# A change to a kernel

A Trainium2 kernel in raw Bass. Each change is traced through the code before it is run; then its result is given, and at the end why.

## The inputs

From the reference program:

~~~python
kernel_name = 'mk_lm_tower_d1_tok_ids768_r4_b79e98'
~~~

The reference program's inputs, by name, type and shape:

~~~text
x: int32 [2, 1024]
L0_tok_link_ids: int32 [8]
L0_tok_wte: float32 [50257, 192]
L0_tok_gamma: float32 [192]
L0_tok_beta: float32 [192]
L0_tok_W_proj: float32 [512, 192]
L0_tok_W_val: float32 [512, 192]
L0_tok_W_out: float32 [192, 512]
L0_tok_value_traces: float32 [8, 64, 64]
L0_attn_W_qkv: float32 [192, 576]
L0_attn_b_qkv: float32 [576]
L0_attn_W_proj: float32 [192, 192]
L0_attn_b_proj: float32 [192]
L0_attn_W_gp: float32 [192, 49]
L0_attn_alpha: float32 []
L0_ffn_phi: float32 [64, 16, 192]
L0_ffn_ln_g: float32 [64, 192]
L0_ffn_ln_b: float32 [64, 192]
L0_ffn_w1: float32 [64, 192, 384]
L0_ffn_b1: float32 [64, 384]
L0_ffn_w2: float32 [64, 384, 192]
L0_ffn_b2: float32 [64, 192]
~~~

## The kernel

This version passes the check below. Parts that the changes do not touch are left out, as marked.

~~~python
from contextlib import ExitStack
import concourse.bass as bass
from concourse import mybir
F32 = mybir.dt.float32
F32R = mybir.dt.float32r
I32 = mybir.dt.int32
ALU = mybir.AluOpType
ACT = mybir.ActivationFunctionType
AX = mybir.AxisListType.X
P = 128
def build(nc, a, out):
    NB, S = a["x"].shape
    D = a["L0_tok_wte"].shape[1]
    HD = a["L0_tok_W_proj"].shape[0]
    HEADS, DT, _ = a["L0_tok_value_traces"].shape
    G = a["L0_attn_W_gp"].shape[1]
    NE, NP, _ = a["L0_ffn_phi"].shape
    HID = a["L0_ffn_w1"].shape[2]
    NL = a["L0_tok_link_ids"].shape[0]
    DB = D - P
    Q = 64
    KT = S // P
    NT = NB * KT
    C = S // Q
    SLOTS = C + 1
    HP = HD // P
    PC = P + 3 * DB + 2
    CB1, CB2 = P, P + 2 * DB
    W2N = D + G + 1
    NS = NE * NP
    ST = NS // P
    EPT = P // NP
    GE = 4
    NG = NE // GE
    DH = D // 2
    HC = HID // P
    SCALE = float(D) ** -0.5
    TRACE_LR, TRACE_DECAY, ERASE_LR = 0.1, 0.99, 1.0
# ... lines 39 to 42 left out
    moe_in = ExitStack()
    def sb(name, shape, dt=F32, where=None):
        return (where or ctx).enter_context(nc.sbuf_tensor(name, shape, dt))
    def sem(name):
        return ctx.enter_context(nc.semaphore(name))
    with ctx:
        ident = sb("ident", [P, P])
        res = sb("res", [P, NT, D])
# ... lines 51 to 53 left out
        lnT = sb("lnT", [DH, 4, NE])
        st6 = sb("st6", [P, NT, 6])
        mv = sb("mv", [P, NT, 2])
        ve = sb("ve", [P, NT])
        rstd = sb("rstd", [P, NT])
        nmr = sb("nmr", [P, NT])
        mhalf = sb("mhalf", [P, 32])
# ... lines 61 to 97 left out
        XH = sb("XH", [P, 2, NB * SLOTS * Q], F32R, front)
        XL = sb("XL", [P, 2, NB * SLOTS * Q], F32R, front)
# ... lines 100 to 154 left out
        ec = sb("ec", [P, NT, NS])
        rsC = sb("rsC", [P, NT])
        riC = sb("riC", [P, NT])
        nmC = sb("nmC", [P, NT])
        nmD = sb("nmD", [P, NB * ST])
        csD = sb("csD", [P, NB * ST])
        ciD = sb("ciD", [P, NB * ST])
        xsT = sb("xsT", [DH + 1, 2, NE, NB, NP])
        xs = sb("xs", [P, 2, D])
# ... lines 164 to 166 left out
        ls = sb("ls", [P, KT, NS], where=moe_in)
        dt_ = sb("dt_", [P, S], where=moe_in)
        ds = sb("ds", [P, KT, P], where=moe_in)
        x2 = sb("x2", [P, NT, D], where=moe_in)
        x2t = sb("x2t", [P, 2, P + 2 * DB], where=moe_in)
        X2H = sb("X2H", [P, 2, 2, P], F32R, moe_in)
        X2L = sb("X2L", [P, 2, 2, P], F32R, moe_in)
        moe_in.close()
        RING = 3
# ... lines 176 to 184 left out
        ys_dram = nc.dram_tensor("ys_dram", [NG, P, D], F32, kind="Internal").ap()
        ps = ctx.enter_context(nc.psum_tensor("ps", [P, 8, 512], F32))
        def bank(k, n=1):
            return ps[:, k:k + n, :].rearrange("p k c -> p (k c)")
        names = """in_ids in_tok in_mix in_attn in_phi barrier
# ... lines 190 to 200 left out
            f_stats f_rstd  x2t_ready x2T_filled x2h_ready x2l_ready l_filled  lmax_ready c_exp
            dT_filled dmax_ready d_exp d_filled d_copied_a d_copied_v xs_filled xs_sum xs_scaled xs_stats xs_rstd xs_norm xsT_filled
            xsT_ready xsT_ones
# ... lines 204 to 210 left out
        ENGINES = 5
        def meet(eng, n):
            eng.drain().then_inc(m["barrier"], 1)
            eng.wait_ge(m["barrier"], ENGINES * n)
        block = ctx.enter_context(nc.Block())
        SETUP = ["wpA", "wpB1", "wpB2", "wqT", "wkT", "wvT3", "kA", "kB1", "kB2", "vA", "vB1", "vB2",
                 "wvA", "wvB", "woA", "woB", "bpA", "bpB", "nA", "nB1", "nB2"]
        at = {n: k for k, n in enumerate(SETUP)}
        def setup_bank(name):
            return bank(6 + at[name] % 2)
        @block.sync
        def _(sp):
# ... lines 223 to 225 left out
            sp.dma_start(ids[P - 1:P, C:C + 2], x_rows[P - 1:P, 0:2]).then_inc(m["in_ids"], 16)
            sp.dma_start(ident[:], a["c_ident"]).then_inc(m["in_ids"], 16)
            sp.dma_start(links[:], a["L0_tok_link_ids"].unsqueeze(0).broadcast_to([P, NL])).then_inc(m["in_tok"], 16)
            sp.dma_start(valid[:], a["c_valid"]).then_inc(m["in_tok"], 16)
            sp.dma_start(gam[:], a["L0_tok_gamma"].unsqueeze(0).broadcast_to([P, D])).then_inc(m["in_tok"], 16)
# ... lines 231 to 289 left out
        def _(pool):
            pc = [0]
            def link(ins):
                pc[0] += 1
                ins.then_inc(m["p_chain"], 1)
                pool.wait_ge(m["p_chain"], pc[0])
            nc.gpsimd.memset(ones[:], 1.0).then_inc(m["ones_ready"], 1)
            link(nc.gpsimd.memset(mhalf[:], -0.5))
            pool.wait_ge(m["idx_ready"], 1)
            for i in range(NB * (KT + 1)):
                nc.gpsimd.indirect_dma_start(
                    tok[:, i, :], None, a["L0_tok_wte"], bass.IndirectOffsetOnAxis(ap=idx[:, i:i + 1], axis=0)
                ).then_inc(gathered[i], 16)
            nc.gpsimd.memset(XL[DB:P, 1, :].bitcast(F32), 1.0).then_inc(m["xl_ones"], 1)
            pool.wait_ge(m["xl_ones"], 1)
            nc.gpsimd.memset(X1L[DB:P, 1, :].bitcast(F32), 1.0).then_inc(m["xl_ones"], 1)
            pool.wait_ge(m["xl_ones"], 2)
            def rsqrt(i, eps):
                link(nc.gpsimd.tensor_scalar(ve[:, i:i + 1], mv[:, i, 1:2], eps, None, ALU.add))
                return nc.gpsimd.tensor_tensor(rstd[:, i:i + 1], ve[:, i:i + 1], mhalf[:, 0:1], ALU.pow)
            def head_factors(i):
                pool.wait_ge(m["q_normed"], i + 1)
                link(nc.gpsimd.tensor_scalar(fac[:, i, :], ss[:, i, :], 1e-16, None, ALU.max))
                link(nc.gpsimd.tensor_tensor(fac[:, i, :], fac[:, i, :], mhalf[:, 0:HEADS], ALU.pow))
                nc.gpsimd.tensor_scalar(fac[:, i, :], fac[:, i, :], mask[:, i:i + 1], None, ALU.mult).then_inc(m["q_fac"], 1)
            pool.wait_ge(m["mask_ready"], 1)
            for s in range(NT + 4):
                if s < NT:
                    pool.wait_ge(m["front_stats"], s + 1)
                    link(rsqrt(s, 1e-5))
                    nc.gpsimd.tensor_scalar(rm[:, s:s + 1], rstd[:, s:s + 1], mask[:, s:s + 1], None,
                                            ALU.mult).then_inc(m["front_rstd"], 1)
                if 3 <= s < NT + 3:
                    head_factors(s - 3)
            def ln_factors(i, eps, done):
                link(rsqrt(i, eps))
                nc.gpsimd.tensor_scalar(nmr[:, i:i + 1], mv[:, i, 0:1], rstd[:, i:i + 1], -1.0,
                                        ALU.mult, ALU.mult).then_inc(done, 1)
            for i in range(NT):
                pool.wait_ge(m["h_stats"], i + 1)
                ln_factors(i, 1e-5, m["h_rstd"])
            meet(pool, 1)
            nc.gpsimd.memset(gw[:], 0.0).then_inc(m["half_ready"], 1)
            pool.wait_ge(m["ph_summed"], 1)
            link(nc.gpsimd.tensor_scalar(prs[:], pss[:], 1e-6, None, ALU.add))
            nc.gpsimd.tensor_tensor(prs[:].rearrange("p c k -> p (c k)"), prs[:].rearrange("p c k -> p (c k)"),
                                    mhalf[:, 0:2 * NP], ALU.pow).then_inc(m["ph_rsqrt"], 1)
            meet(pool, 2)
            nc.gpsimd.memset(xsT[DH:DH + 1, 1, :, :, :], 1.0).then_inc(m["xsT_ones"], 1)
            pool.wait_ge(m["xsT_ones"], 1)
            for b in range(NB):
                for k in range(KT):
                    i = b * KT + k
                    pool.wait_ge(m["f_stats"], i + 1)
                    ln_factors(i, 1e-5, m["f_rstd"])
                for t in range(ST):
                    pool.wait_ge(m["xs_stats"], b * ST + t + 1)
                    ln_factors(b * ST + t, 1e-5, m["xs_rstd"])
            meet(pool, 3)
        @block.tensor
        def _(pe):
            mm = nc.tensor.matmul
            def fill(name):
                k = at[name]
                if k >= 2:
                    pe.wait_ge(m["setup_taken"], k - 1)
                return setup_bank(name)
            def filled(ins):
                ins.then_inc(m["setup_filled"], 1)
            def permute(dst, src, n):
                for b in range(NB):
                    for jj in range(2):
                        last = mm(dst[jj * Q:(jj + 1) * Q, b * n:(b + 1) * n], ident[:, b * Q:(b + 1) * Q],
                                  src[:, jj:2 * n:2], start=True, stop=True)
                return last
            def product(dst, xH, xL, wAh, wAl, wB1, wB2):
                mm(dst, xH(0, P), wAh, start=True, stop=False)
                mm(dst, xH(0, P), wAl, start=False, stop=False)
                mm(dst, xL(0, P), wAh, start=False, stop=False)
                mm(dst, xH(1, P), wB1, start=False, stop=False)
                return mm(dst, xL(1, DB + 2), wB2, start=False, stop=True)
# ... lines 371 to 417 left out
            def slots(b, s):
                lo = (b * SLOTS + s) * Q
                return slice(lo, lo + P)
            gram = bank(4)[:, 0:HP * DT].rearrange("p (t c) -> p t c", t=HP)
            cpr = bank(5)
            def tok_T(i):
                pe.wait_ge(m["xh_ready"], i + 1)
                if i >= 2:
                    pe.wait_ge(m["xl_ready"], i - 1)
                d = bank(i % 2)
                nc.tensor.transpose(d[:, 0:P], xh[:, i % 3, 0:P], ident[:])
                nc.tensor.transpose(d[:, P:2 * P], xh[:, i % 3, P:P + 2 * DB], ident[:]).then_inc(m["xT_filled"], 1)
            def cprime(i):
                b, k = divmod(i, KT)
                nxt = b * (KT + 1) + k + 1
                pe.wait_ge(gathered[nxt], 16)
                mm(cpr[:, 0:D], xm[:, i % 3, 0:P], tok[:, nxt, :], start=(i == 0), stop=False, skip_group_check=True)
                mm(cpr[0:DB + 1, 256:256 + D], xm[:, i % 3, P:D + 1], tok[:, nxt, :], start=False, stop=False,
                   skip_group_check=True).then_inc(m["cprime_done"], 1)
            def q_proj(i):
                b, k = divmod(i, KT)
                pe.wait_ge(m["xl_ready"], i + 1)
                if i >= 2:
                    pe.wait_ge(m["qe_ready"], i - 1)
                c = slots(b, 2 * k + 1)
                product(bank(2 + i % 2), lambda h, n: XH[0:n, h, c], lambda h, n: XL[0:n, h, c],
                        wpAh[:], wpAl[:], wpB1[:], wpB2[:]).then_inc(m["q_filled"], 1)
            def grams(i):
                pe.wait_ge(m["qe_ready"], i + 1)
                for h in range(HEADS):
                    t, r = divmod(h, 2)
                    q = qe[:, i % 2, h * DT:(h + 1) * DT]
                    last = mm(gram[r * DT:(r + 1) * DT, t, :], q, q, start=(i == 0 and t == 0), stop=False,
                              skip_group_check=True)
                last.then_inc(m["gram_done"], 1)
# ... lines 453 to 501 left out
            def x1_T(i):
                pe.wait_ge(m["x1_ready"], i + 1)
                if i >= 2:
                    pe.wait_ge(m["x1l_ready"], i - 1)
                d = bank(3 + i % 2)
                nc.tensor.transpose(d[:, 0:P], x1t[:, i % 3, 0:P], ident[:])
                nc.tensor.transpose(d[:, P:2 * P], x1t[:, i % 3, P:P + 2 * DB], ident[:]).then_inc(m["x1T_filled"], 1)
            def value_proj(i):
                pe.wait_ge(m["x1l_ready"], i + 1)
                if i >= 2:
                    pe.wait_ge(m["pr_taken"], i - 1)
                c = slice(i * P, (i + 1) * P)
                product(bank(5 + i % 2)[:, 0:W2N], lambda h, n: X1H[0:n, h, c], lambda h, n: X1L[0:n, h, c],
                        vAh[:], vAl[:], vB1[:], vB2[:]).then_inc(m["pr_filled"], 1)
# ... lines 516 to 623 left out
            def x2_T(i):
                pe.wait_ge(m["x2t_ready"], i + 1)
                if i >= 2:
                    pe.wait_ge(m["x2l_ready"], i - 1)
                d = bank(6 + i % 2)
                nc.tensor.transpose(d[:, 0:P], x2t[:, i % 2, 0:P], ident[:])
                nc.tensor.transpose(d[:, P:2 * P], x2t[:, i % 2, P:P + 2 * DB], ident[:]).then_inc(m["x2T_filled"], 1)
            def logits(i):
                pe.wait_ge(m["x2l_ready"], i + 1)
                if i >= 2:
                    pe.wait_ge(m["c_exp"], i - 1)
                for hf in range(2):
                    d = bank(2 * (i % 2) + hf)
                    c = slice(hf * 512, (hf + 1) * 512)
                    xHt, xLt = X2H[:, i % 2], X2L[:, i % 2]
                    mm(d, xHt[:, 0, :], phAh[:, c], start=True, stop=False)
                    mm(d, xHt[:, 0, :], phAl[:, c], start=False, stop=False)
                    mm(d, xLt[:, 0, :], phAh[:, c], start=False, stop=False)
                    mm(d, xHt[:, 1, :], phB[:, c], start=False, stop=False)
                    last = mm(d, xLt[0:DB, 1, :], phB[0:DB, c], start=False, stop=True)
                last.then_inc(m["l_filled"], 1)
            def logits_T(j):
                b, t = divmod(j, ST)
                if t >= 2:
                    pe.wait_ge(m["d_exp"], j - 1)
                for k in range(KT):
                    last = nc.tensor.transpose(bank(2 * (t % 2) + k // 4)[:, (k % 4) * P:(k % 4 + 1) * P],
                                               ls[:, k, t * P:(t + 1) * P], ident[:])
                last.then_inc(m["dT_filled"], 1)
            def dispatch_T(j):
                b, t = divmod(j, ST)
                pe.wait_ge(m["d_exp"], j + 1)
                if j >= 1:
                    pe.wait_ge(m["d_copied_a"], j)
                    pe.wait_ge(m["d_copied_v"], j)
                for k in range(KT):
                    last = nc.tensor.transpose(bank(4 + k // 4)[:, (k % 4) * P:(k % 4 + 1) * P],
                                               dt_[:, k * P:(k + 1) * P], ident[:])
                    if k % 4 == 3:
                        last.then_inc(m["d_filled"], 1)
            def dispatch(j):
                b, t = divmod(j, ST)
                if j >= 1:
                    pe.wait_ge(m["xs_scaled"], j)
                for k in range(KT):
                    if k == 0:
                        pe.wait_ge(m["d_copied_a"], j + 1)
                    if k == KT // 2:
                        pe.wait_ge(m["d_copied_v"], j + 1)
                    last = mm(bank(6)[:, 0:D], ds[:, k, :], x2[:, b * KT + k, :], start=(k == 0), stop=(k == KT - 1))
                last.then_inc(m["xs_filled"], 1)
            def xs_T(j):
                pe.wait_ge(m["xs_norm"], j + 1)
                if j >= 1:
                    pe.wait_ge(m["xsT_ready"], j)
                d = bank(7)
                nc.tensor.transpose(d[0:DH, 0:P], xs[:, j % 2, 0:DH], ident[:])
                nc.tensor.transpose(d[0:DH, P:2 * P], xs[:, j % 2, DH:D], ident[:]).then_inc(m["xsT_filled"], 1)
            for b in range(NB):
                if b:
                    pe.wait_ge(m["xsT_ready"], b * ST)
                    pe.wait_ge(m["xs_scaled"], b * ST)
                for s in range(KT + 1):
                    if s < KT:
                        x2_T(b * KT + s)
                    if s >= 1:
                        logits(b * KT + s - 1)
                pe.wait_ge(m["c_exp"], (b + 1) * KT)
                pe.wait_ge(m["lmax_ready"], (b + 1) * KT)
                for s in range(ST + 2):
                    j = b * ST + s
                    if 1 <= s < ST + 1:
                        dispatch_T(j - 1)
                    if s < ST:
                        logits_T(j)
                    if 1 <= s < ST + 1:
                        dispatch(j - 1)
                    if s >= 2:
                        xs_T(j - 2)
            meet(pe, 3)
            def hidden(g):
                r = g % RING
                pe.wait_ge(w_loaded[r], 16 * (3 + GE) * (g // RING + 1))
                if g >= 1:
                    pe.wait_ge(m["hid_gelu"], g)
                for half in range(2):
                    n = DH + half
                    for j in range(GE):
                        last = mm(bank(0)[32 * j:32 * j + 32, 0:HID],
                                  xsT[0:n, half, GE * g + j, :, :].rearrange("d b s -> d (b s)"),
                                  w1r[r][0:n, j, half, :], start=(half == 0), stop=(half == 1),
                                  tile_position=(0, 32 * j))
                last.then_inc(m["hid_filled"], 1)
            def hidden_T(g):
                pe.wait_ge(m["hid_gelu"], g + 1)
                if g >= 1:
                    pe.wait_ge(m["hT_ready"], g)
                for c in range(HC):
                    last = nc.tensor.transpose(bank(1)[:, c * P:(c + 1) * P], hs[:, g % 2, c * P:(c + 1) * P], ident[:])
                last.then_inc(m["hT_filled"], 1)
# ... lines 724 to 751 left out
            LAG = 4
# ... lines 753 to 764 left out
        def _(act):
            sc = nc.scalar
            ac = [0]
            def link(ins):
                ac[0] += 1
                ins.then_inc(m["a_chain"], 1)
                act.wait_ge(m["a_chain"], ac[0])
# ... lines 772 to 830 left out
            def group_weights(i):
                act.wait_ge(m["gw_filled"], i + 1)
                if i >= 1:
                    act.wait_ge(m["z_ready"], i)
                sc.copy(gws[:], bank(2, 2)).then_inc(m["gw_copied"], 1)
            def exps(i):
                act.wait_ge(m["norm_ready"], i + 1)
                sc.activation(zz[:, i % 2, :], zz[:, i % 2, :], ACT.Exp, bias=nmx[:, i:i + 1],
                              accum_out=rsum[:, i:i + 1]).then_inc(m["e_ready"], 1)
            def turn(i):
                act.wait_ge(m["et_filled"], 2 * i + 1)
                if i >= 1:
                    act.wait_ge(m["o_filled"], i)
                sc.copy(et[:, 0:KT // 2, :].rearrange("p k c -> p (k c)"), bank(4)).then_inc(m["et_copied_a"], 1)
            for s in range(NT + 1):
                if s >= 1:
# ... lines 847 to 851 left out
            def x2_tile(i):
                act.wait_ge(m["f_rstd"], i + 1)
                if i >= 2:
                    act.wait_ge(m["x2T_filled"], i - 1)
                sc.activation(x2[:, i, :], res[:, i, :], ACT.Identity, bias=nmr[:, i:i + 1], scale=rstd[:, i:i + 1])
                sc.activation(x2t[:, i % 2, 0:D], res[:, i, :], ACT.Identity, bias=nmr[:, i:i + 1], scale=rstd[:, i:i + 1])
                sc.activation(x2t[:, i % 2, D:D + DB], res[:, i, P:D], ACT.Identity, bias=nmr[:, i:i + 1],
                              scale=rstd[:, i:i + 1]).then_inc(m["x2t_ready"], 1)
            def x2_hi(i):
                act.wait_ge(m["x2T_filled"], i + 1)
                if i >= 2:
                    act.wait_ge(m["l_filled"], i - 1)
                sc.copy(X2H[:, i % 2, :, :], bank(6 + i % 2)[:, 0:2 * P].rearrange("p (h c) -> p h c", h=2)
                        ).then_inc(m["x2h_ready"], 1)
            def c_exps(i):
                act.wait_ge(m["lmax_ready"], i + 1)
                sc.activation(ec[:, i, :], bank(2 * (i % 2), 2), ACT.Exp, bias=nmC[:, i:i + 1],
                              accum_out=rsC[:, i:i + 1]).then_inc(m["c_exp"], 1)
            for b in range(NB):
                for s in range(KT + 2):
                    if s < KT:
                        x2_tile(b * KT + s)
                    if 1 <= s < KT + 1:
                        x2_hi(b * KT + s - 1)
                    if s >= 2:
                        c_exps(b * KT + s - 2)
                for s in range(ST + 2):
                    j = b * ST + s
                    if s < ST:
                        act.wait_ge(m["dmax_ready"], j + 1)
                        if s >= 1:
                            act.wait_ge(m["d_filled"], 2 * j)
                        sc.activation(dt_[:], bank(2 * (s % 2), 2), ACT.Exp, bias=nmD[:, j:j + 1],
                                      accum_out=csD[:, j:j + 1]).then_inc(m["d_exp"], 1)
                        act.wait_ge(m["d_filled"], 2 * j + 1)
                        if j >= 1:
                            act.wait_ge(m["xs_filled"], j)
                        sc.copy(ds[:, 0:KT // 2, :].rearrange("p k c -> p (k c)"), bank(4)).then_inc(m["d_copied_a"], 1)
                    if 1 <= s < ST + 1:
                        q = j - 1
                        act.wait_ge(m["xs_filled"], q + 1)
                        act.wait_ge(m["xs_sum"], q + 1)
                        if q >= 2:
                            act.wait_ge(m["xsT_filled"], q - 1)
                        sc.activation(xs[:, q % 2, :], bank(6)[:, 0:D], ACT.Copy, scale=ciD[:, q:q + 1]
                                      ).then_inc(m["xs_scaled"], 1)
            meet(act, 3)
            def gelus(g):
                act.wait_ge(m["hid_filled"], g + 1)
                if g >= 2:
                    act.wait_ge(m["hT_filled"], g - 1)
                sc.activation(hs[:, g % 2, :], bank(0)[:, 0:HID], ACT.Gelu).then_inc(m["hid_gelu"], 1)
            def c_turn(u):
                act.wait_ge(m["cT_filled"], u + 1)
                if u >= 2:
                    act.wait_ge(m["yp_filled"], KT * (u - 1))
                sc.copy(ct[:, u % 2].rearrange("p k c -> p (k c)"), bank(3, 2)).then_inc(m["cT_copied"], 1)
            LAG = 4
            for s in range(NG + LAG):
# ... lines 911 to 915 left out
        def _(dve):
            v = nc.vector
            vc = [0]
            def link(ins):
                vc[0] += 1
                ins.then_inc(m["v_chain"], 1)
                dve.wait_ge(m["v_chain"], vc[0])
            def bc(ap, shape):
                return ap.broadcast_to(shape)
# ... lines 925 to 949 left out
            def take(name):
                dve.wait_ge(m["setup_filled"], at[name] + 1)
                return setup_bank(name)
            def taken(ins):
                ins.then_inc(m["setup_taken"], 1)
            def f(ap):
                return ap.bitcast(F32)
# ... lines 957 to 992 left out
            def stats(i):
                t = (i // KT) * (KT + 1) + i % KT
                dve.wait_ge(gathered[t], 16)
                link(v.bn_stats(st6[:, i, :], tok[:, t, :]))
                v.bn_aggr(mv[:, i, :], st6[:, i, :]).then_inc(m["front_stats"], 1)
# ... lines 998 to 1022 left out
            def norms(i):
                dve.wait_ge(m["q_squared"], i + 1)
                v.tensor_reduce(ss[:, i, :], sq[:, i % 2, :].rearrange("p (h c) -> p h c", h=HEADS), AX,
                                ALU.add).then_inc(m["q_normed"], 1)
            def erase_q(i):
                dve.wait_ge(m["q_fac"], i + 1)
                if i >= 2:
                    dve.wait_ge(m["gram_done"], i - 1)
                v.tensor_tensor(qe[:, i % 2, :].rearrange("p (h c) -> p h c", h=HEADS),
                                bank(2 + i % 2).rearrange("p (h c) -> p h c", h=HEADS),
                                bc(fac[:, i, :].unsqueeze(2), [P, HEADS, DT]), ALU.mult).then_inc(m["qe_ready"], 1)
# ... lines 1034 to 1138 left out
            def turn(i):
                dve.wait_ge(m["et_filled"], 2 * i + 2)
                if i >= 1:
                    dve.wait_ge(m["o_filled"], i)
                v.tensor_copy(et[:, KT // 2:KT, :].rearrange("p k c -> p (k c)"), bank(5)).then_inc(m["et_copied_v"], 1)
            def weight(i):
                dve.wait_ge(m["e_ready"], i + 1)
                link(v.reciprocal(rinv[:, i:i + 1], rsum[:, i:i + 1]))
                link(v.tensor_scalar(cn[:, i:i + 1], rinv[:, i:i + 1], aw[:, 3:4], None, ALU.mult))
            def finish(i):
                d = bank(6 + i % 2)
                dve.wait_ge(m["o_filled"], i + 1)
                link(v.tensor_tensor(res[:, i, :], d[:, 256:256 + D], res[:, i, :], ALU.add))
                v.scalar_tensor_tensor(res[:, i, :], d[:, 0:D], cn[:, i:i + 1], res[:, i, :], ALU.mult,
                                       ALU.add).then_inc(m["o_taken"], 1)
            for s in range(NT + 1):
                if s >= 1:
# ... lines 1156 to 1163 left out
            def f_stats(i):
                link(v.bn_stats(st6[:, i, :], res[:, i, :]))
                v.bn_aggr(mv[:, i, :], st6[:, i, :]).then_inc(m["f_stats"], 1)
            def x2_lo(i):
                dve.wait_ge(m["x2h_ready"], i + 1)
                d = bank(6 + i % 2)
                if i >= 2:
                    dve.wait_ge(m["l_filled"], i - 1)
                v.tensor_tensor(X2L[:, i % 2, 0, :], d[:, 0:P], f(X2H[:, i % 2, 0, :]), ALU.subtract)
                v.tensor_tensor(X2L[0:DB, i % 2, 1, :], d[0:DB, P:2 * P], f(X2H[0:DB, i % 2, 1, :]), ALU.subtract
                                ).then_inc(m["x2l_ready"], 1)
            def l_tile(i):
                b, k = divmod(i, KT)
                dve.wait_ge(m["l_filled"], i + 1)
                if b and k == 0:
                    dve.wait_ge(m["dT_filled"], ST * b)
                d = bank(2 * (i % 2), 2)
                link(v.tensor_reduce(nmC[:, i:i + 1], d, AX, ALU.max, negate=True))
                v.tensor_copy(ls[:, k, :], d).then_inc(m["lmax_ready"], 1)
            for b in range(NB):
                for s in range(KT + 2):
                    if s < KT:
                        if b:
                            dve.wait_ge(m["xs_norm"], ST)
                        f_stats(b * KT + s)
                    if 1 <= s < KT + 1:
                        x2_lo(b * KT + s - 1)
                    if s >= 2:
                        l_tile(b * KT + s - 2)
                for s in range(ST + 2):
                    j = b * ST + s
                    if s < ST:
                        dve.wait_ge(m["dT_filled"], j + 1)
                        v.tensor_reduce(nmD[:, j:j + 1], bank(2 * (s % 2), 2), AX, ALU.max, negate=True
                                        ).then_inc(m["dmax_ready"], 1)
                        dve.wait_ge(m["d_filled"], 2 * j + 2)
                        if j >= 1:
                            dve.wait_ge(m["xs_filled"], j)
                        v.tensor_copy(ds[:, KT // 2:KT, :].rearrange("p k c -> p (k c)"), bank(5)).then_inc(m["d_copied_v"], 1)
                    if 1 <= s < ST + 1:
                        q = j - 1
                        dve.wait_ge(m["d_exp"], q + 1)
                        v.reciprocal(ciD[:, q:q + 1], csD[:, q:q + 1]).then_inc(m["xs_sum"], 1)
                        dve.wait_ge(m["xs_scaled"], q + 1)
                        link(v.bn_stats(st6[:, q, :], xs[:, q % 2, :]))
                        v.bn_aggr(mv[:, q, :], st6[:, q, :]).then_inc(m["xs_stats"], 1)
                        dve.wait_ge(m["xs_rstd"], q + 1)
                        v.tensor_scalar(xs[:, q % 2, :], xs[:, q % 2, :], rstd[:, q:q + 1], nmr[:, q:q + 1], ALU.mult,
                                        ALU.add).then_inc(m["xs_norm"], 1)
                    if s >= 2:
                        q = j - 2
                        bq_, t = divmod(q, ST)
                        dve.wait_ge(m["xsT_filled"], q + 1)
                        for half in range(2):
                            e = slice(EPT * t, EPT * (t + 1))
                            dst = xsT[0:DH, half, e, bq_, :]
                            src = bank(7)[0:DH, half * P:(half + 1) * P].rearrange("d (e s) -> d e s", s=NP)
                            link(v.tensor_tensor(dst, src, bc(lnT[:, half, e].unsqueeze(2), [DH, EPT, NP]), ALU.mult))
                            last = v.tensor_tensor(dst, dst, bc(lnT[:, 2 + half, e].unsqueeze(2), [DH, EPT, NP]), ALU.add)
                        last.then_inc(m["xsT_ready"], 1)
            v.reciprocal(riC[:], rsC[:])
            meet(dve, 3)
            def h_turn(g):
                dve.wait_ge(m["hT_filled"], g + 1)
                if g >= 2:
                    dve.wait_ge(m["y_filled"], g - 1)
                v.tensor_copy(hT[:, g % 2].rearrange("p c r -> p (c r)"), bank(1)[:, 0:HC * P]).then_inc(m["hT_ready"], 1)
            def y_bias(g):
                dve.wait_ge(m["y_filled"], g + 1)
                if g >= 2:
                    dve.wait_ge(ys_stored[g % 2], 16 * (g // 2))
                v.tensor_tensor(ysb[:, g % 2, :], bank(2)[:, 0:D], b2r[g % RING][:], ALU.add).then_inc(m["y_ready"], 1)
            def add_up(u):
                t, b = divmod(u, NB)
# ... lines 1238 to 1244 left out
            LAG = 4
# ... lines 1246 to 1252 left out
INPUTS = ["x", "L0_tok_link_ids", "L0_tok_wte", "L0_tok_gamma", "L0_tok_beta", "L0_tok_W_proj", "L0_tok_W_val",
# ... lines 1254 to 1256 left out
def kernel(**inputs):
# ... lines 1258 to 1269 left out
    for n, v in data.items():
        arrays[f"in_{n}"] = v
        args[n] = nc.dram_tensor(f"in_{n}", v.shape, mybir.dt.from_np(v.dtype), kind="ExternalInput").ap()
    out = nc.dram_tensor("out", [nb, s, d], F32, kind="ExternalOutput").ap()
# ... lines 1274 to 1277 left out
~~~

## The check

Each version is built for the chip and then run in the instruction-level simulator with its race detector on. The run must end, and the outputs must be finite and agree with the reference within bounds. A version can fail by a data race, a semaphore race, a deadlock, NaN or inf, wrong values, a read of memory that it has not written, or a refusal by the build. The simulator fills memory that was never written with NaN and refuses most reads of bytes that still belong to an earlier tile.

## Change 1, to the kernel above

~~~diff
--- before.py
+++ after.py
@@ -156,21 +156,21 @@
         rsC = sb("rsC", [P, NT])
         riC = sb("riC", [P, NT])
         nmC = sb("nmC", [P, NT])
-        nmD = sb("nmD", [P, NB * ST])
-        csD = sb("csD", [P, NB * ST])
-        ciD = sb("ciD", [P, NB * ST])
         xsT = sb("xsT", [DH + 1, 2, NE, NB, NP])
-        xs = sb("xs", [P, 2, D])
         w1r = [sb("w1r0", [DH + 1, GE, 2, HID])]
         w2r = [sb("w2r0", [P, GE, HC, D])]
         b2r = [sb("b2r0", [P, D])]
         ls = sb("ls", [P, KT, NS], where=moe_in)
-        dt_ = sb("dt_", [P, S], where=moe_in)
-        ds = sb("ds", [P, KT, P], where=moe_in)
-        x2 = sb("x2", [P, NT, D], where=moe_in)
-        x2t = sb("x2t", [P, 2, P + 2 * DB], where=moe_in)
+        top = sb("top", [P, NS], where=moe_in)
+        ctop = sb("ctop", [P, NS], where=moe_in)
+        x2 = sb("x2", [P, NT, 1 + P + 2 * DB], where=moe_in)
         X2H = sb("X2H", [P, 2, 2, P], F32R, moe_in)
         X2L = sb("X2L", [P, 2, 2, P], F32R, moe_in)
+        xs = sb("xs", [P, ST, D], where=moe_in)
+        ci = sb("ci", [P, NB, ST], where=moe_in)
+        xst6 = sb("xst6", [P, ST, 6], where=moe_in)
+        xmv = sb("xmv", [P, ST, 2], where=moe_in)
+        xve = sb("xve", [P, ST], where=moe_in)
         moe_in.close()
         RING = 3
         for r in range(1, RING):
@@ -198,9 +198,9 @@
             u_filled u_taken qp_filled qph_taken qpl_taken  alpha_exp
             s_filled gw_filled gw_copied z_ready e_ready et_filled et_copied_a et_copied_v o_filled o_taken
             norm_ready  ph_filled ph_copied ph_squared ph_summed ph_rsqrt ph_scaled ph_hi  ln_filled ln_taken
-            f_stats f_rstd  x2t_ready x2T_filled x2h_ready x2l_ready l_filled  lmax_ready c_exp
-            dT_filled dmax_ready d_exp d_filled d_copied_a d_copied_v xs_filled xs_sum xs_scaled xs_stats xs_rstd xs_norm xsT_filled
-            xsT_ready xsT_ones
+            f_stats f_rstd x2_ready x2t_ready x2T_filled x2h_ready x2l_ready l_filled l_copied lmax_ready c_exp
+            top_ready ctop_ready d_shifted d_exp dispatched xs_taken xs_ready xs_stats xs_rstd xs_norm xsT_filled
+            xsT_ready xsT_ones x2l_ones
             hid_filled hid_gelu hT_filled hT_ready y_filled y_ready cT_filled cT_copied
             yp_filled yp_taken   stored""".split()
         m = {n: sem(n) for n in names}
@@ -213,6 +213,8 @@
             eng.drain().then_inc(m["barrier"], 1)
             eng.wait_ge(m["barrier"], ENGINES * n)
         block = ctx.enter_context(nc.Block())
+        def logit_bank(i):
+            return 4 if i < KT and i % 2 else 0
         SETUP = ["wpA", "wpB1", "wpB2", "wqT", "wkT", "wvT3", "kA", "kB1", "kB2", "vA", "vB1", "vB2",
                  "wvA", "wvB", "woA", "woB", "bpA", "bpB", "nA", "nB1", "nB2"]
         at = {n: k for k, n in enumerate(SETUP)}
@@ -334,17 +336,32 @@
             link(nc.gpsimd.tensor_scalar(prs[:], pss[:], 1e-6, None, ALU.add))
             nc.gpsimd.tensor_tensor(prs[:].rearrange("p c k -> p (c k)"), prs[:].rearrange("p c k -> p (c k)"),
                                     mhalf[:, 0:2 * NP], ALU.pow).then_inc(m["ph_rsqrt"], 1)
+            for i in range(NT):
+                pool.wait_ge(m["f_stats"], i + 1)
+                ln_factors(i, 1e-5, m["f_rstd"])
             meet(pool, 2)
             nc.gpsimd.memset(xsT[DH:DH + 1, 1, :, :, :], 1.0).then_inc(m["xsT_ones"], 1)
             pool.wait_ge(m["xsT_ones"], 1)
+            for i in range(NT):
+                pool.wait_ge(m["x2_ready"], i + 1)
+                nc.gpsimd.tensor_copy(x2[:, i, 1 + D:1 + D + DB], x2[:, i, 1 + P:1 + D]).then_inc(m["x2t_ready"], 1)
+            def all_tokens_top(b):
+                pool.wait_ge(m["x2t_ready"], NT)
+                pool.wait_ge(m["top_ready"], KT * (b + 1))
+                if b:
+                    pool.wait_ge(m["d_shifted"], KT * b)
+                nc.gpsimd.partition_all_reduce(ctop[:], top[:], P, bass.bass_isa.ReduceOp.max).then_inc(m["ctop_ready"], 1)
+                pool.wait_ge(m["ctop_ready"], b + 1)
+            def xs_factors(b):
+                pool.wait_ge(m["xs_stats"], b + 1)
+                link(nc.gpsimd.tensor_scalar(xve[:], xmv[:, :, 1], 1e-5, None, ALU.add))
+                nc.gpsimd.tensor_tensor(xve[:], xve[:], mhalf[:, 0:ST], ALU.pow).then_inc(m["xs_rstd"], 1)
+            all_tokens_top(0)
+            for k in range(KT):
+                nc.gpsimd.tensor_tensor(ls[:, k, :], ls[:, k, :], ctop[:], ALU.subtract).then_inc(m["d_shifted"], 1)
+            all_tokens_top(1)
             for b in range(NB):
-                for k in range(KT):
-                    i = b * KT + k
-                    pool.wait_ge(m["f_stats"], i + 1)
-                    ln_factors(i, 1e-5, m["f_rstd"])
-                for t in range(ST):
-                    pool.wait_ge(m["xs_stats"], b * ST + t + 1)
-                    ln_factors(b * ST + t, 1e-5, m["xs_rstd"])
+                xs_factors(b)
             meet(pool, 3)
         @block.tensor
         def _(pe):
@@ -625,15 +642,18 @@
                 pe.wait_ge(m["x2t_ready"], i + 1)
                 if i >= 2:
                     pe.wait_ge(m["x2l_ready"], i - 1)
-                d = bank(6 + i % 2)
-                nc.tensor.transpose(d[:, 0:P], x2t[:, i % 2, 0:P], ident[:])
-                nc.tensor.transpose(d[:, P:2 * P], x2t[:, i % 2, P:P + 2 * DB], ident[:]).then_inc(m["x2T_filled"], 1)
+                d = bank(2 + i % 2)
+                nc.tensor.transpose(d[:, 0:P], x2[:, i, 1:1 + P], ident[:])
+                nc.tensor.transpose(d[:, P:2 * P], x2[:, i, 1 + P:1 + P + 2 * DB], ident[:]).then_inc(m["x2T_filled"], 1)
             def logits(i):
                 pe.wait_ge(m["x2l_ready"], i + 1)
-                if i >= 2:
-                    pe.wait_ge(m["c_exp"], i - 1)
+                if i >= 1:
+                    n = i if i > KT else i - 1
+                    if n:
+                        pe.wait_ge(m["c_exp"], n)
+                        pe.wait_ge(m["l_copied"], n)
                 for hf in range(2):
-                    d = bank(2 * (i % 2) + hf)
+                    d = bank(logit_bank(i) + hf)
                     c = slice(hf * 512, (hf + 1) * 512)
                     xHt, xLt = X2H[:, i % 2], X2L[:, i % 2]
                     mm(d, xHt[:, 0, :], phAh[:, c], start=True, stop=False)
@@ -642,64 +662,46 @@
                     mm(d, xHt[:, 1, :], phB[:, c], start=False, stop=False)
                     last = mm(d, xLt[0:DB, 1, :], phB[0:DB, c], start=False, stop=True)
                 last.then_inc(m["l_filled"], 1)
-            def logits_T(j):
-                b, t = divmod(j, ST)
-                if t >= 2:
-                    pe.wait_ge(m["d_exp"], j - 1)
-                for k in range(KT):
-                    last = nc.tensor.transpose(bank(2 * (t % 2) + k // 4)[:, (k % 4) * P:(k % 4 + 1) * P],
-                                               ls[:, k, t * P:(t + 1) * P], ident[:])
-                last.then_inc(m["dT_filled"], 1)
-            def dispatch_T(j):
-                b, t = divmod(j, ST)
-                pe.wait_ge(m["d_exp"], j + 1)
-                if j >= 1:
-                    pe.wait_ge(m["d_copied_a"], j)
-                    pe.wait_ge(m["d_copied_v"], j)
-                for k in range(KT):
-                    last = nc.tensor.transpose(bank(4 + k // 4)[:, (k % 4) * P:(k % 4 + 1) * P],
-                                               dt_[:, k * P:(k + 1) * P], ident[:])
-                    if k % 4 == 3:
-                        last.then_inc(m["d_filled"], 1)
-            def dispatch(j):
-                b, t = divmod(j, ST)
-                if j >= 1:
-                    pe.wait_ge(m["xs_scaled"], j)
-                for k in range(KT):
-                    if k == 0:
-                        pe.wait_ge(m["d_copied_a"], j + 1)
-                    if k == KT // 2:
-                        pe.wait_ge(m["d_copied_v"], j + 1)
-                    last = mm(bank(6)[:, 0:D], ds[:, k, :], x2[:, b * KT + k, :], start=(k == 0), stop=(k == KT - 1))
-                last.then_inc(m["xs_filled"], 1)
-            def xs_T(j):
-                pe.wait_ge(m["xs_norm"], j + 1)
-                if j >= 1:
-                    pe.wait_ge(m["xsT_ready"], j)
-                d = bank(7)
-                nc.tensor.transpose(d[0:DH, 0:P], xs[:, j % 2, 0:DH], ident[:])
-                nc.tensor.transpose(d[0:DH, P:2 * P], xs[:, j % 2, DH:D], ident[:]).then_inc(m["xsT_filled"], 1)
-            for b in range(NB):
+            def dispatch(b, k):
+                i = b * KT + k
+                pe.wait_ge(m["d_exp"], i + 1)
+                if k == 0:
+                    if b:
+                        pe.wait_ge(m["xs_taken"], b)
+                    else:
+                        pe.wait_ge(m["c_exp"], KT)
+                        pe.wait_ge(m["l_copied"], KT)
+                for t in range(ST):
+                    d = bank(4 + t // 2)[:, (t % 2) * 256:(t % 2) * 256 + 1 + D]
+                    last = mm(d, ls[:, k, t * P:(t + 1) * P], x2[:, i, 0:1 + D], start=(k == 0 and t % 2 == 0),
+                              stop=(k == KT - 1), skip_group_check=True)
+                last.then_inc(m["dispatched"], 1)
+            def xs_T(b):
+                pe.wait_ge(m["xs_norm"], b + 1)
                 if b:
-                    pe.wait_ge(m["xsT_ready"], b * ST)
-                    pe.wait_ge(m["xs_scaled"], b * ST)
-                for s in range(KT + 1):
-                    if s < KT:
-                        x2_T(b * KT + s)
-                    if s >= 1:
-                        logits(b * KT + s - 1)
-                pe.wait_ge(m["c_exp"], (b + 1) * KT)
-                pe.wait_ge(m["lmax_ready"], (b + 1) * KT)
-                for s in range(ST + 2):
-                    j = b * ST + s
-                    if 1 <= s < ST + 1:
-                        dispatch_T(j - 1)
-                    if s < ST:
-                        logits_T(j)
-                    if 1 <= s < ST + 1:
-                        dispatch(j - 1)
-                    if s >= 2:
-                        xs_T(j - 2)
+                    pe.wait_ge(m["xsT_ready"], b)
+                for half in range(2):
+                    for t in range(ST):
+                        last = nc.tensor.transpose(bank(2 * half + t // 4)[0:DH, (t % 4) * P:(t % 4 + 1) * P],
+                                                   xs[:, t, half * DH:(half + 1) * DH], ident[:])
+                last.then_inc(m["xsT_filled"], 1)
+            pe.wait_ge(m["x2l_ones"], 1)
+            for s in range(KT + 1):
+                x2_T(s)
+                if s >= 1:
+                    logits(s - 1)
+            logits(KT)
+            dispatch(0, 0)
+            for s in range(1, KT):
+                x2_T(KT + s)
+                dispatch(0, s)
+                logits(KT + s)
+            pe.wait_ge(m["c_exp"], NT)
+            pe.wait_ge(m["l_copied"], NT)
+            xs_T(0)
+            for k in range(KT):
+                dispatch(1, k)
+            xs_T(1)
             meet(pe, 3)
             def hidden(g):
                 r = g % RING
@@ -851,50 +853,48 @@
             meet(act, 2)
             def x2_tile(i):
                 act.wait_ge(m["f_rstd"], i + 1)
-                if i >= 2:
-                    act.wait_ge(m["x2T_filled"], i - 1)
-                sc.activation(x2[:, i, :], res[:, i, :], ACT.Identity, bias=nmr[:, i:i + 1], scale=rstd[:, i:i + 1])
-                sc.activation(x2t[:, i % 2, 0:D], res[:, i, :], ACT.Identity, bias=nmr[:, i:i + 1], scale=rstd[:, i:i + 1])
-                sc.activation(x2t[:, i % 2, D:D + DB], res[:, i, P:D], ACT.Identity, bias=nmr[:, i:i + 1],
-                              scale=rstd[:, i:i + 1]).then_inc(m["x2t_ready"], 1)
+                sc.activation(x2[:, i, 1:1 + D], res[:, i, :], ACT.Identity, bias=nmr[:, i:i + 1], scale=rstd[:, i:i + 1]
+                              ).then_inc(m["x2_ready"], 1)
             def x2_hi(i):
                 act.wait_ge(m["x2T_filled"], i + 1)
                 if i >= 2:
                     act.wait_ge(m["l_filled"], i - 1)
-                sc.copy(X2H[:, i % 2, :, :], bank(6 + i % 2)[:, 0:2 * P].rearrange("p (h c) -> p h c", h=2)
+                sc.copy(X2H[:, i % 2, :, :], bank(2 + i % 2)[:, 0:2 * P].rearrange("p (h c) -> p h c", h=2)
                         ).then_inc(m["x2h_ready"], 1)
             def c_exps(i):
                 act.wait_ge(m["lmax_ready"], i + 1)
-                sc.activation(ec[:, i, :], bank(2 * (i % 2), 2), ACT.Exp, bias=nmC[:, i:i + 1],
+                sc.activation(ec[:, i, :], bank(logit_bank(i), 2), ACT.Exp, bias=nmC[:, i:i + 1],
                               accum_out=rsC[:, i:i + 1]).then_inc(m["c_exp"], 1)
-            for b in range(NB):
-                for s in range(KT + 2):
-                    if s < KT:
-                        x2_tile(b * KT + s)
-                    if 1 <= s < KT + 1:
-                        x2_hi(b * KT + s - 1)
-                    if s >= 2:
-                        c_exps(b * KT + s - 2)
-                for s in range(ST + 2):
-                    j = b * ST + s
-                    if s < ST:
-                        act.wait_ge(m["dmax_ready"], j + 1)
-                        if s >= 1:
-                            act.wait_ge(m["d_filled"], 2 * j)
-                        sc.activation(dt_[:], bank(2 * (s % 2), 2), ACT.Exp, bias=nmD[:, j:j + 1],
-                                      accum_out=csD[:, j:j + 1]).then_inc(m["d_exp"], 1)
-                        act.wait_ge(m["d_filled"], 2 * j + 1)
-                        if j >= 1:
-                            act.wait_ge(m["xs_filled"], j)
-                        sc.copy(ds[:, 0:KT // 2, :].rearrange("p k c -> p (k c)"), bank(4)).then_inc(m["d_copied_a"], 1)
-                    if 1 <= s < ST + 1:
-                        q = j - 1
-                        act.wait_ge(m["xs_filled"], q + 1)
-                        act.wait_ge(m["xs_sum"], q + 1)
-                        if q >= 2:
-                            act.wait_ge(m["xsT_filled"], q - 1)
-                        sc.activation(xs[:, q % 2, :], bank(6)[:, 0:D], ACT.Copy, scale=ciD[:, q:q + 1]
-                                      ).then_inc(m["xs_scaled"], 1)
+            def l_copy(i):
+                b, k = divmod(i, KT)
+                act.wait_ge(m["l_filled"], i + 1)
+                if b:
+                    act.wait_ge(m["dispatched"], i - KT + 1)
+                sc.copy(ls[:, k, :], bank(logit_bank(i), 2)).then_inc(m["l_copied"], 1)
+            def d_exps(b, k):
+                i = b * KT + k
+                act.wait_ge(m["d_shifted"], i + 1)
+                sc.activation(ls[:, k, :], ls[:, k, :], ACT.Exp).then_inc(m["d_exp"], 1)
+            for s in range(KT + 2):
+                if s < KT:
+                    x2_tile(s)
+                if 1 <= s < KT + 1:
+                    x2_hi(s - 1)
+                if s >= 2:
+                    l_copy(s - 2)
+                    c_exps(s - 2)
+                if s < KT:
+                    x2_tile(KT + s)
+            x2_hi(KT)
+            d_exps(0, 0)
+            for s in range(KT):
+                if s + 1 < KT:
+                    x2_hi(KT + s + 1)
+                    d_exps(0, s + 1)
+                c_exps(KT + s)
+                l_copy(KT + s)
+            for k in range(KT):
+                d_exps(1, k)
             meet(act, 3)
             def gelus(g):
                 act.wait_ge(m["hid_filled"], g + 1)
@@ -1151,6 +1151,9 @@
                 link(v.tensor_tensor(res[:, i, :], d[:, 256:256 + D], res[:, i, :], ALU.add))
                 v.scalar_tensor_tensor(res[:, i, :], d[:, 0:D], cn[:, i:i + 1], res[:, i, :], ALU.mult,
                                        ALU.add).then_inc(m["o_taken"], 1)
+                dve.wait_ge(m["o_taken"], i + 1)
+                link(v.bn_stats(st6[:, i, :], res[:, i, :]))
+                v.bn_aggr(mv[:, i, :], st6[:, i, :]).then_inc(m["f_stats"], 1)
             for s in range(NT + 1):
                 if s >= 1:
                     weight(s - 1)
@@ -1161,66 +1164,76 @@
                     finish(s - 1)
             meet(dve, 2)
             v.memset(f(X2L[DB:P, :, 1, :]), 1.0)
-            def f_stats(i):
-                link(v.bn_stats(st6[:, i, :], res[:, i, :]))
-                v.bn_aggr(mv[:, i, :], st6[:, i, :]).then_inc(m["f_stats"], 1)
+            v.memset(x2[:, :, 0:1], 1.0).then_inc(m["x2l_ones"], 1)
             def x2_lo(i):
                 dve.wait_ge(m["x2h_ready"], i + 1)
-                d = bank(6 + i % 2)
+                d = bank(2 + i % 2)
                 if i >= 2:
                     dve.wait_ge(m["l_filled"], i - 1)
                 v.tensor_tensor(X2L[:, i % 2, 0, :], d[:, 0:P], f(X2H[:, i % 2, 0, :]), ALU.subtract)
                 v.tensor_tensor(X2L[0:DB, i % 2, 1, :], d[0:DB, P:2 * P], f(X2H[0:DB, i % 2, 1, :]), ALU.subtract
                                 ).then_inc(m["x2l_ready"], 1)
-            def l_tile(i):
+            def l_max(i):
+                dve.wait_ge(m["l_filled"], i + 1)
+                v.tensor_reduce(nmC[:, i:i + 1], bank(logit_bank(i), 2), AX, ALU.max, negate=True
+                                ).then_inc(m["lmax_ready"], 1)
+            def l_top(i):
                 b, k = divmod(i, KT)
-                dve.wait_ge(m["l_filled"], i + 1)
-                if b and k == 0:
-                    dve.wait_ge(m["dT_filled"], ST * b)
-                d = bank(2 * (i % 2), 2)
-                link(v.tensor_reduce(nmC[:, i:i + 1], d, AX, ALU.max, negate=True))
-                v.tensor_copy(ls[:, k, :], d).then_inc(m["lmax_ready"], 1)
-            for b in range(NB):
-                for s in range(KT + 2):
-                    if s < KT:
-                        if b:
-                            dve.wait_ge(m["xs_norm"], ST)
-                        f_stats(b * KT + s)
-                    if 1 <= s < KT + 1:
-                        x2_lo(b * KT + s - 1)
-                    if s >= 2:
-                        l_tile(b * KT + s - 2)
-                for s in range(ST + 2):
-                    j = b * ST + s
-                    if s < ST:
-                        dve.wait_ge(m["dT_filled"], j + 1)
-                        v.tensor_reduce(nmD[:, j:j + 1], bank(2 * (s % 2), 2), AX, ALU.max, negate=True
-                                        ).then_inc(m["dmax_ready"], 1)
-                        dve.wait_ge(m["d_filled"], 2 * j + 2)
-                        if j >= 1:
-                            dve.wait_ge(m["xs_filled"], j)
-                        v.tensor_copy(ds[:, KT // 2:KT, :].rearrange("p k c -> p (k c)"), bank(5)).then_inc(m["d_copied_v"], 1)
-                    if 1 <= s < ST + 1:
-                        q = j - 1
-                        dve.wait_ge(m["d_exp"], q + 1)
-                        v.reciprocal(ciD[:, q:q + 1], csD[:, q:q + 1]).then_inc(m["xs_sum"], 1)
-                        dve.wait_ge(m["xs_scaled"], q + 1)
-                        link(v.bn_stats(st6[:, q, :], xs[:, q % 2, :]))
-                        v.bn_aggr(mv[:, q, :], st6[:, q, :]).then_inc(m["xs_stats"], 1)
-                        dve.wait_ge(m["xs_rstd"], q + 1)
-                        v.tensor_scalar(xs[:, q % 2, :], xs[:, q % 2, :], rstd[:, q:q + 1], nmr[:, q:q + 1], ALU.mult,
-                                        ALU.add).then_inc(m["xs_norm"], 1)
-                    if s >= 2:
-                        q = j - 2
-                        bq_, t = divmod(q, ST)
-                        dve.wait_ge(m["xsT_filled"], q + 1)
-                        for half in range(2):
-                            e = slice(EPT * t, EPT * (t + 1))
-                            dst = xsT[0:DH, half, e, bq_, :]
-                            src = bank(7)[0:DH, half * P:(half + 1) * P].rearrange("d (e s) -> d e s", s=NP)
-                            link(v.tensor_tensor(dst, src, bc(lnT[:, half, e].unsqueeze(2), [DH, EPT, NP]), ALU.mult))
-                            last = v.tensor_tensor(dst, dst, bc(lnT[:, 2 + half, e].unsqueeze(2), [DH, EPT, NP]), ALU.add)
-                        last.then_inc(m["xsT_ready"], 1)
+                dve.wait_ge(m["l_copied"], i + 1)
+                if k == 0:
+                    if b:
+                        dve.wait_ge(m["ctop_ready"], b)
+                    v.tensor_copy(top[:], ls[:, 0, :]).then_inc(m["top_ready"], 1)
+                else:
+                    dve.wait_ge(m["top_ready"], i)
+                    v.tensor_tensor(top[:], top[:], ls[:, k, :], ALU.max).then_inc(m["top_ready"], 1)
+            def xs_tiles(b):
+                acc = bank(4, 4).rearrange("p (t c) -> p t c", c=256)
+                dve.wait_ge(m["dispatched"], KT * (b + 1))
+                if b:
+                    dve.wait_ge(m["xsT_filled"], b)
+                link(v.reciprocal(ci[:, b, :], acc[:, :, 0]))
+                v.tensor_tensor(xs[:], acc[:, :, 1:1 + D], bc(ci[:, b, :].unsqueeze(2), [P, ST, D]), ALU.mult
+                                ).then_inc(m["xs_taken"], 1)
+                dve.wait_ge(m["xs_taken"], b + 1)
+                for t in range(ST):
+                    last = v.bn_stats(xst6[:, t, :], xs[:, t, :])
+                link(last)
+                for t in range(ST):
+                    last = v.bn_aggr(xmv[:, t, :], xst6[:, t, :])
+                last.then_inc(m["xs_stats"], 1)
+                dve.wait_ge(m["xs_rstd"], b + 1)
+                for t in range(ST):
+                    last = v.tensor_scalar(xs[:, t, :], xs[:, t, :], xmv[:, t, 0:1], xve[:, t:t + 1], ALU.subtract, ALU.mult)
+                last.then_inc(m["xs_norm"], 1)
+            def xsT_tiles(b):
+                dve.wait_ge(m["xsT_filled"], b + 1)
+                for half in range(2):
+                    dst = xsT[0:DH, half, :, b, :]
+                    src = bank(2 * half, 2)[0:DH, :].rearrange("d (e s) -> d e s", s=NP)
+                    link(v.tensor_tensor(dst, src, bc(lnT[:, half, :].unsqueeze(2), [DH, NE, NP]), ALU.mult))
+                    last = v.tensor_tensor(dst, dst, bc(lnT[:, 2 + half, :].unsqueeze(2), [DH, NE, NP]), ALU.add)
+                last.then_inc(m["xsT_ready"], 1)
+            for s in range(KT + 2):
+                if 1 <= s < KT + 1:
+                    x2_lo(s - 1)
+                if s >= 2:
+                    l_max(s - 2)
+                    l_top(s - 2)
+            x2_lo(KT)
+            for s in range(KT):
+                l_max(KT + s)
+                if s + 1 < KT:
+                    x2_lo(KT + s + 1)
+                l_top(KT + s)
+            xs_tiles(0)
+            dve.wait_ge(m["ctop_ready"], 2)
+            for k in range(KT):
+                v.tensor_tensor(ls[:, k, :], ls[:, k, :], ctop[:], ALU.subtract).then_inc(m["d_shifted"], 1)
+                if k == 0:
+                    xsT_tiles(0)
+            xs_tiles(1)
+            xsT_tiles(1)
             v.reciprocal(riC[:], rsC[:])
             meet(dve, 3)
             def h_turn(g):
~~~

### Trace

1. Hunks in order.
 - Buffers: `nmD`, `csD`, `ciD`, `dt_`, `ds`, `x2t` and the old `xs` go. `top`, `ctop`, `ci`, `xst6`, `xmv`, `xve` and an `xs` of [P, ST, D] come. `x2` widens to 1+P+2*DB.
 - Semaphores: `x2_ready`, `l_copied`, `top_ready`, `ctop_ready`, `d_shifted`, `dispatched`, `xs_taken`, `x2l_ones` are new. `logit_bank(i)` picks bank 4 or 0.
 - Pool: LN factors move before `meet(pool, 2)`. New are the `x2` tail copies, two all-reduces into `ctop`, the shifts of `ls`, and `xs_factors`.
 - PE: `x2_T` uses banks 2 and 3, `logits` uses banks 0-1 and 4-5, `dispatch` accumulates in banks 4-7, `xs_T` uses banks 0-3.
 - ACT: one write of `x2` per tile, `l_copy`, `d_exps`, and a new interleaved order.
 - DVE: stats move into `finish`; new are the ones column, `l_max`, `l_top`, `xs_tiles`, `xsT_tiles`.

2. Sizes. The logits fill two 512-column banks, so NS = 1024 and ST = 8. The old `dt_` of width S took two banks, so S = 1024 and KT = 8. Both `all_tokens_top(0)` and `(1)` imply NB = 2, so NT = 16. The full-height X2H copy of a 2*DB-row transpose gives DB = 64, D = 192, DH = 96. The `x2` row is 257 floats: column 0 is the one, 1..192 the data, and 193..256 the duplicate tail.

3. Who writes each `x2` range first? Column 0 comes from `v.memset(x2[:, :, 0:1], 1.0)` with `x2l_ones`, on which PE waits. Data comes from ACT `x2_tile`. The tail comes from Pool, reading `x2[:, i, 1 + P:1 + D]` and writing 193..256. The ranges cover the row, with no gap and no overlap.

4. Moved statistics. `finish(i)` now waits `o_taken >= i + 1` before bn_stats reads `res[:, i, :]`, and a link sits between bn_stats and bn_aggr. Pool waits `f_stats >= i + 1` before reading `mv`. The previous Pool reads of `mv` precede `meet(pool, 1)`. Any reader of `rstd` or `nmr` in the omitted attention lines is not visible. In the printed lines the write of `res` is followed by an ordered read.

5. Dispatch in PSUM. t = 0..7 lands in banks 4,4,5,5,6,6,7,7 at columns 0 and 256, width 193. `start=(k == 0 and t % 2 == 0)` clears the bank's bits once; the odd t then finds clear bits and overwrites. That agrees with the Trainium skill's page "PSUM — Partial Sum Buffer", which allows `first_mm` only on the first matmul in a bank when groups use disjoint columns. `bank(4, 4)` viewed at c=256 gives eight accumulators, and the sum is column 0 of each.

6. Do banks 4-7 collide with logits? For i = 7 `logit_bank` is 4, for i = 8 it is 0. `dispatch(0, 0)` waits `c_exp >= 8` and `l_copied >= 8`, so banks 4-5 are released. `logits(8)` has n = 7, which covers tile 6 in bank 0; `logits(9)` has n = 9, which covers tile 8 in bank 0. `xs_T(0)` waits `c_exp`, `l_copied` >= 16, then writes 0-3. X2 transposes in 2-3 are read out before `x2l_ready`, which the last logits already awaited.

7. `top`, `ctop` and `ls`. The first reduce waits `top_ready >= 8`. DVE overwrites `top` for tile 8 only after `ctop_ready >= 1`. The second waits `top_ready >= 16` and `d_shifted >= 8`. DVE's shifts begin after `ctop_ready >= 2`, so Pool's eight increments of `d_shifted` precede DVE's eight. `l_copy(8)` waits `dispatched >= 1`, when PE has read `ls[:, 0]`. `ls[:, k]` is exponentiated only after its shift. The reduce call's exact signature is not settled by printed lines.

8. Does the interleave deadlock? PE issues x2_T(8), logits(7), logits(8), dispatch(0,0). ACT issues x2_hi(8) and d_exps(0,0), which needs Pool's shift, which needs top tiles 0..7 from DVE. DVE reaches l_top(7) before x2_lo(8). Next PE issues x2_T(9) and dispatch(0,1); ACT has x2_hi(9), d_exps(0,1), c_exps(8), l_copy(8). Each wait points to earlier work, and the last trip, x2_hi(15) with d_exps(0,7), has the same form. No cycle is found.

9. The count `x2_ready` remains. Pool waits
 `pool.wait_ge(m["x2_ready"], i + 1)` and reads tile i. This is right only if ACT issues tiles in order 0, 1, 2. The ACT loop has `x2_tile(s)` at the top and `x2_tile(KT + s)` at the bottom of the same trip. By hand:
 - s = 0: tile 0 (count 1), tile 8 (count 2).
 - s = 1: tile 1 (3), x2_hi(0), tile 9 (4).
 - s = 2: tile 2 (5), x2_hi(1), l_copy(0), c_exps(0), tile 10 (6).
 - s = 7: tile 7 (15), tile 15 (16).

10. Is tile 1 covered by another wait on Pool? At i = 1 Pool waits for count 2, met by tiles 0 and 8. It then issues `tensor_copy(x2[:, 1, 193:257], x2[:, 1, 129:193])` while ACT writes `x2[:, 1, 1:193]`. Before it Pool waits only on `xsT_ones` and on `x2_ready` 1. `f_rstd` orders Pool's factors before ACT, the wrong direction. Nothing orders the write before the read.

11. Does it worsen at i = 2? Count 3 means tiles 0, 8, 1. ACT's tile 2 follows x2_hi(0) and tile 9, so Pool can read a tile not yet written. At i = 7 count 8 means tiles 0..3 and 8..11, with tile 7 four trips away. At i = 8 count 9 includes tile 8, and at i = 15 count 16 includes all; the second half closes. PE inherits the gap: x2_T(1) waits `x2t_ready >= 2`, which follows only tiles 0 and 8, yet reads `x2[:, 1, 1:129]` from ACT.

12. Remaining places. `xs_tiles(1)` waits `xsT_filled >= 1` before overwriting `xs`; `xs_factors` uses its own `xve` with a link; `xs_T(1)` waits `xsT_ready >= 1`. These close.

13. Weighing. The finding at steps 9-11 depends on no omitted line. The copy of tile 1 and ACT's write of tile 1 are unordered on every schedule, and this is the earliest faulty access in the phase. Unwritten or stale bytes, perhaps NaN, could follow for tiles 2 to 7, but the unordered pair comes first, so a race detector should name it. The forecast is a data race on `x2` between ACT and Pool, with the matching ACT to PE pair behind it.

Verdict before the run: it fails with a data race (chance of passing: 4 in 100).

### Result

The version failed with a data race.

~~~text
RaceCondition: Single-core race (core 0)
READ(x2) without proper synchronization with prior op WRITE(x2) which is Activation instruction #173, but this READ is only synchronized with Activation instructions through #172.
Prior Instruction I-4153 : ACT Activation wait:S[f_rstd]>=2 out=[dt.float32@x2_set+258:[[4112, 128], [1, 192]]] in=[dt.float32@res_set+192:[[3072, 128], [1, 192]], dt.float32@nmr_set+1:[[16, 128], [1, 1]], dt.float32@rstd_set+1:[[16, 128], [1, 1]], 0] func=ActivationFunctionType.Identity  update:S[x2_ready]++1
Current Instruction I-796 :  PL TensorCopy wait:S[x2_ready]>=2 out=[dt.float32@x2_set+450:[[4112, 128], [1, 64]]] in=[dt.float32@x2_set+386:[[4112, 128], [1, 64]]]  update:S[x2t_ready]++1
~~~

## Trying a fix

Steps 9 to 11 found this fault: Pool I-796 reads tile 1 of `x2` after `x2_ready` >= 2, met by tiles 0 and 8, while I-4153 makes count 3. A repair needs each tile's own count; changing Pool's wait also orders PE through `x2t_ready`.

~~~diff
--- before.py
+++ after.py
@@ -344,5 +344,5 @@
             pool.wait_ge(m["xsT_ones"], 1)
             for i in range(NT):
-                pool.wait_ge(m["x2_ready"], i + 1)
+                pool.wait_ge(m["x2_ready"], 2 * (i % KT) + i // KT + 1)
                 nc.gpsimd.tensor_copy(x2[:, i, 1 + D:1 + D + DB], x2[:, i, 1 + P:1 + D]).then_inc(m["x2t_ready"], 1)
             def all_tokens_top(b):
~~~

Tiles 0 to 7 now wait for counts 1, 3, to 15, and tiles 8 to 15 for 2, 4, to 16, which is the order of ACT's writes. Each tile `s` precedes the `x2_hi` and `l_copy` calls of its trip, so the later waits should close no cycle. The race ended the run early, so the reduce, the dispatch sums and the final values are untested; a fault hidden there is the main risk. Chance of passing: 84 in 100.

The patched version failed with a data race.

~~~text
PsumBankConflict: PSUM bank conflict (core 0): Activation READ(ps) and the earlier DVE READ(ps) both use PSUM bank 0, partitions 0-31, and nothing orders them: the earlier instruction is DVE instruction #518 and engine Activation is only synchronized with DVE instructions through #515. Two engines may not access one 2048-byte PSUM bank within the same 32-partition quadrant at the same time, reads included and whether or not their bytes overlap (here partitions 0-127 on DVE and 0-127 on Activation): the bank is one single-ported RAM per partition and the hardware does not arbitrate. On trn2 the NEFF runs to completion and NRT reports TRAINIUM_NC_ERROR_TYPE_PSUM_COLLISION (NRT_EXEC_COMPLETED_WITH_ERR, code 1004), a colliding read can return corrupted data and a colliding Activation or DVE write is mostly dropped; measured for every pairing of a PE write, an Activation read or write and a DVE read or write in one block, clean across quadrants and across banks. Order the two with a semaphore wait, or put them on different banks. (neuron-cc's scheduler fences such pairs, in a pass concour
~~~

### A second try, on top of the first

The run shows no `x2` race any more: the first fault is gone and another that it hid shows. ACT reads bank 0 while DVE #518 reads it, with ACT synchronised only through DVE #515; the message is cut. In the first half `l_copy(s - 2)` comes before `c_exps(s - 2)` and waits only on `l_filled`, the count on which `l_max` also waits, so both read `logit_bank(i)` at once; steps 6 and 8 missed that pair. In the second half `c_exps` comes first and has already waited for `lmax_ready`. The change's ACT copy in `l_copy` set it off: before, DVE made the copy, and ACT read afterwards. A repair has to put `l_copy` after `l_max`; waiting on `lmax_ready` does so, and covers `l_filled` through DVE.

~~~diff
--- before.py
+++ after.py
@@ -868,5 +868,5 @@
             def l_copy(i):
                 b, k = divmod(i, KT)
-                act.wait_ge(m["l_filled"], i + 1)
+                act.wait_ge(m["lmax_ready"], i + 1)
                 if b:
                     act.wait_ge(m["dispatched"], i - KT + 1)
~~~

`l_max(i)` now ends before ACT's copy, and `c_exps` follows on ACT, so the readers of a logit bank are ordered. DVE issues `l_max` before `l_top`, which waits for the copy, and `c_exps` beside it already has the same wait, so no cycle appears. Banks 2-3 pass from `x2_hi` to `x2_lo`, and banks 4-7 have DVE alone after dispatch. Untested reduce, sums and values remain the risk. Chance of passing: 84 in 100.

The patched version passed the check.

The run confirms both patches together: the check ends without a race or a bank conflict, though the patched version was not run on a chip. It cures both faults. Pool's counts follow ACT's order exactly. The second patch gives up the first-half overlap of `l_copy` with `l_max`, which one bank does not allow; it was not run without the first. Pool's formula now depends on ACT's loop order. The second try's "has to" is too strict: in the first half `l_max` after `l_copy` would order the two readers as well (not run). Its "`c_exps` follows on ACT" holds for the first half; in the second `c_exps` comes before `l_copy`, and both follow `l_max`.

## Why change 1 failed

A wait covers a tile only where its count reaches the tile's place in the producer's issue order. The tile's own count, which the first try says a repair needs, is the smallest that does. Before the change ACT issued `x2_tile` in index order, so PE's wait for `i + 1` was exact.

For the second fault, the Trainium skill's page on PSUM makes two engines' accesses to one bank and quadrant at the same time an error, reads included. Before, `lmax_ready` came after both DVE reads.

The first fault could do harm on a chip too: the skill's architecture page calls unsynced access to the same memory a real hazard. Pool could copy unwritten values for tiles 1 to 7 (not run).

The trace in hindsight. Step 9 decided the first fault by listing the issue order; steps 10 and 11 followed it to tile 1, and the reported pair is the one named.

One overstatement: step 10 says "Before it Pool waits only on `xsT_ones` and on `x2_ready` 1". Pool also waited on `f_stats` up to 16 and on the barrier; none of these orders ACT's tile 1.

Step 6 compared the logits with later writers of their banks, but not the two readers of one tile, `l_copy` and `l_max`; the second fault lay there. The ACT to PE pair of step 11 was not reported; in the patched version Pool's wait closes it through `x2t_ready`.

Step 7's doubt about the all-reduce call is settled for this check, as the build accepted it and the patched version's outputs agree. That run also ended, so step 8's order, with the two patched waits, does not deadlock. Step 8 calls the trip with `x2_hi(15)` and `d_exps(0, 7)` the last; in ACT's loop it is s = 6, and the last, s = 7, holds only `c_exps(15)` and `l_copy(15)`. The readers of `rstd` and `nmr` that step 4 left open raised no fault there.

To carry over. When one semaphore counts tiles and a consumer waits for i + 1 before using tile i, write out the producer's issue order, above all where a change interleaves two halves of the tile range in one loop. When a change moves one of two reads of the same PSUM bank and quadrant to another engine, order the two readers as well.
